# A change to a kernel

A Trainium2 kernel in raw Bass. Each change is traced through the code before it is run; then its result is given, and at the end why.

## The inputs

From the reference program:

~~~python
kernel_name = 'mk_recurrent_d1_jaxref_r2_9564ea'
_drawn_inputs = setup_inputs
def setup_inputs(seed: int=0):
    np.random.seed(seed)
    _w = jnp.asarray
    def _L0_attn_setup():
        import jax, jax.numpy as jnp
        import numpy as np
        D_MODEL = 1024
        N_HEADS = 16
        HEAD_DIM = D_MODEL // N_HEADS
        SCALE = HEAD_DIM ** (-0.5)
        key = jax.random.key(seed)
        ks = jax.random.split(key, 9)
        B, L, D = (4, 2048, D_MODEL)
        s = 1.0 / np.sqrt(D)
        inp = {'x': jax.random.normal(ks[0], (B, L, D), dtype=jnp.float32)}
        inp['Wq'] = jax.random.normal(ks[1], (D, D), dtype=jnp.float32) * s
        inp['bq'] = jnp.zeros((D,), dtype=jnp.float32)
        inp['Wk'] = jax.random.normal(ks[2], (D, D), dtype=jnp.float32) * s
        inp['bk'] = jnp.zeros((D,), dtype=jnp.float32)
        inp['Wv'] = jax.random.normal(ks[3], (D, D), dtype=jnp.float32) * s
        inp['bv'] = jnp.zeros((D,), dtype=jnp.float32)
        inp['Wo'] = jax.random.normal(ks[4], (D, D), dtype=jnp.float32) * s
        inp['bo'] = jnp.zeros((D,), dtype=jnp.float32)
        return inp
    _L0_attn_in = _L0_attn_setup()
    def _L0_ffn_setup():
        import jax, jax.numpy as jnp
        import numpy as np
        E = 8
        K = 2
        CAP = 256
        H = 1024
        F = 4096
        key = jax.random.key(seed)
        ks = jax.random.split(key, 6)
        inp = {'hidden_states': jax.random.normal(ks[0], (2, 512, H), jnp.float32), 'router_w': jax.random.normal(ks[1], (E, H), jnp.float32) * (0.01 / np.sqrt(H)), 'w1': jax.random.normal(ks[2], (F, H), jnp.float32) * (1.0 / np.sqrt(H)), 'b1': jax.random.normal(ks[3], (F,), jnp.float32) * 0.01, 'w2': jax.random.normal(ks[4], (H, F), jnp.float32) * (1.0 / np.sqrt(F)), 'b2': jax.random.normal(ks[5], (H,), jnp.float32) * 0.01}
        return inp
    _L0_ffn_in = _L0_ffn_setup()
    _d = {'L0_attn_x': _L0_attn_in['x'], 'L0_attn_Wq': _L0_attn_in['Wq'], 'L0_attn_bq': _L0_attn_in['bq'], 'L0_attn_Wk': _L0_attn_in['Wk'], 'L0_attn_bk': _L0_attn_in['bk'], 'L0_attn_Wv': _L0_attn_in['Wv'], 'L0_attn_bv': _L0_attn_in['bv'], 'L0_attn_Wo': _L0_attn_in['Wo'], 'L0_attn_bo': _L0_attn_in['bo'], 'L0_ffn_router_w': _L0_ffn_in['router_w'], 'L0_ffn_w1': _L0_ffn_in['w1'], 'L0_ffn_b1': _L0_ffn_in['b1'], 'L0_ffn_w2': _L0_ffn_in['w2'], 'L0_ffn_b2': _L0_ffn_in['b2']}
    _x0 = _d['L0_attn_x']
    _d['L0_attn_x'] = jax.random.normal(jax.random.fold_in(jax.random.key(seed), 1), (4, 1024, 1024), dtype=_x0.dtype)
    del _x0
    return _d
def setup_inputs(seed=0):
    import zlib
    import numpy as np
    out = dict(_drawn_inputs(seed))
    spreads = {'L0_attn_bq': (0.0, 0.432),
     'L0_attn_bk': (0.0, 0.333),
     'L0_attn_bv': (0.0, 0.1),
     'L0_attn_bo': (0.0, 2.0)}
    factors = {'L0_ffn_b1': 8.0, 'L0_ffn_b2': 8.0}
    for name, (base, spread) in spreads.items():
        noise = np.random.default_rng([zlib.crc32(name.encode()), seed]).standard_normal(out[name].shape)
        drawn = base * np.exp(spread * noise) if base else spread * noise
        out[name] = jnp.asarray(drawn.astype(out[name].dtype))
    for name, factor in factors.items():
        out[name] = (out[name] * factor).astype(out[name].dtype)
    return out
~~~

## The kernel

This version passes the check below. Parts that the changes do not touch are left out, as marked.

~~~python
from contextlib import ExitStack
import numpy as np
import concourse.bass as bass
from concourse import mybir
F32 = mybir.dt.float32
F16 = mybir.dt.float16
I32 = mybir.dt.int32
U32 = mybir.dt.uint32
ALU = mybir.AluOpType
ACT = mybir.ActivationFunctionType
AX = mybir.AxisListType
ds = bass.ds
# ... lines 13 to 35 left out
PAIRS = 4
# ... lines 37 to 43 left out
A_OF = {1: "11", 2: "12", 3: "S4", 4: "22", 5: "S1", 6: "S2", 7: "S3"}
B_OF = {1: "11", 2: "21", 3: "22", 4: "T4", 5: "T1", 6: "T2", 7: "T3"}
A_NAMES = ("11", "12", "S2", "S1", "S4", "S3", "22")
# ... lines 47 to 64 left out
def build(nc, x, x_t, w_kv, router, w_up, w_down, b_k, b_v, b_q, b_o, b_1, b_2, out):
# ... lines 66 to 76 left out
    with ExitStack() as ctx:
# ... lines 78 to 95 left out
        acc = arena[:, 0:8192].rearrange("p (t c e) -> p t c e", t=PAIRS, c=4)
# ... lines 97 to 127 left out
        UP_AT = {"11": 0, "12": 1, "22": 2, "S1": 0, "S4": 1, "S2": 2, "S3": 3}
# ... lines 129 to 138 left out
        G_STAGE = {"11": 0, "12": 1, "S4": 1, "22": 2, "21": 3, "S3": 3, "S2": 4, "S1": 5}
# ... lines 140 to 177 left out
        before = xnT_f[:, 13568:13568 + P // 2].bitcast(F16)
# ... lines 179 to 211 left out
        bank = [ctx.enter_context(nc.psum_tensor(f"pair{i}", [P, 2 * BLOCK], F32)) for i in range(4)]
# ... lines 213 to 254 left out
        g_sum, g_hi, g_lo = sem("g_sum"), sem("g_hi"), sem("g_lo")
        down_done, down_added = sem("down_done"), sem("down_added")
# ... lines 257 to 260 left out
        fin_stored = [sem(f"fin_stored{i}") for i in range(PAIRS)]
        block = ctx.enter_context(nc.Block())
        INV_XW = 1.0 / (XS * WS)
        INV_XM = 1.0 / (XS * WM)
        def is_attention(n):
            return n % GROUPS >= FFN_GROUPS
        def attention_quad(k):
            return 4 * (k // (2 * GROUPS)) + k % (2 * GROUPS) - 2 * FFN_GROUPS
        def in_line(k):
            return k % 2 == 1 or k // 2 % GROUPS == 0
        def made(k):
            return ("11", "22", "12", "S2", "S1", "S4", "S3") if in_line(k) else DOWN_A_ORDER
        DOWN_A_ORDER = tuple(DOWN_A)
        def made_count(k, name):
            return 7 * k + made(k).index(name) + 1
        def ended_before(k):
            return k - 1 if k % (2 * GROUPS) and (k % 2 == 0 or k % (2 * GROUPS) == 1) else None
        def f_chunk(k, name):
            w = k // 2 % GROUPS
            w = w if w < FFN_GROUPS else w - FFN_GROUPS
            return 4 * w + 2 * (name[1] == "2") + k % 2
        def slots(k, name):
            at = (k // (2 * GROUPS)) * 2 * BLOCK + (name[0] == "2") * BLOCK
            return slice(at, at + BLOCK)
        def downs_under(n):
            if n % GROUPS == GROUPS - 2:
                return {3: (0,), 4: (1,), 5: (2,), 6: (3,)}
            return {3: (0,), 5: (1,)}
        def downs_in(k):
            if k == 0:
                return 0, (0, 1)
            if k % 2 and k < 2 * GROUPS:
                return (k - 1) // 2, {2 * GROUPS - 1: (4, 5, 6), 2 * GROUPS - 3: ()}.get(k, (2, 3))
            if k == 2 * GROUPS - 2:
                return k // 2 - 1, (2, 3, 4, 5, 6)
            return k // 2 - 1, (4, 5, 6) if 0 < k < 2 * GROUPS else ()
        def behind_adds(k):
            return {2 * FFN_GROUPS: (6,), 2 * GROUPS - 2: (5, 6), 2 * GROUPS - 1: (5, 6)}.get(k, ())
# ... lines 299 to 305 stand in the diff
        def other_bank(k):
            return out_bank(1 - k % 2)
        P7_BANK, P4_BANK = out_bank(2), out_bank(3)
        DOWN_IN_CHAIN = (False, True, True, True, True, False, False)
        def down_banks(j, h):
            return bank[h if DOWN_IN_CHAIN[j] else 2 + h]
        def quad_before(n):
            return 2 * n + (1 if n % GROUPS == GROUPS - 1 else 2)
        def scores(u):
            return bank[2][0:EXPERTS + 1, u * BLOCK:(u + 1) * BLOCK]
        def by_token(u):
            n = (BLOCK // P) * (EXPERTS + 1)
            return bank[0][:, u * BLOCK:u * BLOCK + n].rearrange("p (t e) -> p t e", e=EXPERTS + 1)
        TRANSPOSED, KEPT = (bank[1], bank[3]), (bank[2], bank[3])
        def all_chunks(pair):
            return pair[:, :].rearrange("p (c t) -> p c t", c=CH)
        WKV_BEHIND = ((), (), (0,), (1, 2), (3, 4), (5, 6, 7, 8), (9, 10, 11), (12, 13, 14, 15))
        def read_selected(copy, u, s, pair, at, signal):
            c = slice(4 * (s % 2), 4 * (s % 2) + 4)
            both = bank[pair][:, :].rearrange("p (c w t) -> p c w t", c=4, w=2)
            copy(xT[u][:, s // 2, c, :], both[:, :, 0, :])
            copy(xnT[:, s // 2, c, at], both[:, :, 1, :]).then_inc(signal, 1)
        @block.sync
        def _(sp):
            sp.dma_start(rw_f[:, :, 0:EXPERTS], router).then_inc(router_loaded, 16)
            def load_xt(b, half):
                if b >= 2:
                    sp.wait_ge(scores_done if half else xt_half, b - 1)
                c = slice(CH // 2 * half, CH // 2 * (half + 1))
                sp.dma_start(xt_in[b % 2][:, c, :], x_t[b][:, c, :]).then_inc((xt_late if half else xt_loaded)[b % 2], 16)
            def load_wkv(q):
                if q >= WL:
                    sp.wait_ge(wkv_ready, q - WL + 1)
                sp.dma_start(kv_stage[q], w_kv[q]).then_inc(wkv_loaded[q % WL], 16)
            sp.dma_start(xt_in[0][:, 0:2, :], x_t[0][:, 0:2, :]).then_inc(xt_first, 16)
            sp.dma_start(xt_in[0][:, 2:4, :], x_t[0][:, 2:4, :]).then_inc(xt_loaded[0], 16)
            load_xt(0, 1)
            load_xt(1, 0)
# ... lines 344 to 377 left out
            def load_up_op(a):
# ... lines 379 to 382 left out
                if name[0] == "S":
                    stored(sp, UNITS.index(("up", k, 1)) + 1)
                src = (up_sums if name[0] == "S" else w_up)[k, :, UP_AT[name], :]
                sp.dma_start(up_stage[a % US], src).then_inc(up_loaded[a % US], 16)
            def load_down_op(d):
# ... lines 388 to 391 left out
                if name[0] == "T":
                    stored(sp, UNITS.index(("down", n, 3)) + 1)
# ... lines 394 to 413 left out
            def load_down(n):
                for j in range(7):
                    sp.wait_ge(down_done, 28 * (n - 1) + 4 * j + 4)
# ... lines 417 to 438 left out
            def save_x_sum(i, name):
                sp.wait_ge(xsum_lo, 16)
                sp.dma_start(xop_dram[X_NAMES.index(name)], t_stage[:, i]).then_inc(xsum_saved, 16)
# ... lines 442 to 459 left out
            for n in range(GROUPS - 1):
                for j in range(7):
                    save_up(2 * n + 3, (j,))
                    save_down(n + 1, downs_under(n).get(j, ()))
                if n == 0:
                    sp.wait_ge(down_added, 10)
# ... lines 466 to 469 left out
                elif n < GROUPS - 2:
# ... lines 471 to 478 left out
            for j in range(7):
# ... lines 480 to 486 left out
                for h in (HI, LO):
                    src = (xop_dram[X_NAMES.index(name), :, h] if name[0] == "T"
# ... lines 489 to 494 left out
            load_s(0, range(PAIRS))
            sp.wait_ge(down_added, 14 * (GROUPS - 1))
# ... lines 497 to 503 left out
            for n in range(n0, STEPS):
# ... lines 505 to 511 left out
                else:
                    sp.wait_ge(up_done, 7 * QUADS)
                    sp.wait_ge(s_stored, 128)
                    load_s(1, range(PAIRS))
# ... lines 516 to 518 left out
        def _(pool):
# ... lines 520 to 590 left out
            def save_s(n, sums):
                half = n // GROUPS
                for c, added in sums:
                    pool.wait_ge(down_added, 14 * n + added)
                    tile = HALF_TILES * half + PAIRS * (c // 2)
                    e = slice((c % 2) * BLOCK, (c % 2 + 1) * BLOCK)
                    pool.dma_start(s_dram[tile:tile + PAIRS, :, e].rearrange("t p e -> p t e"), acc[:, :, c, :])\
# ... lines 598 to 603 left out
            for i, n in enumerate((0, 1, 2, 3, 4, 5, 6, 8)):
                if n > FFN_GROUPS - 1:
                    save_s(FFN_GROUPS - 1, FIRST_SUMS + LAST_SUMS)
                for p in range(8):
                    pool.wait_ge(down_done, 28 * n + 4 * min(p, 6) + 4)
# ... lines 609 to 616 left out
            def add_rows(half, i):
                st = HALF_TILES * half + i
                pool.wait_ge(fin_ready, HALF_TILES + LAST_TILES.index(i) + 1 if half else i + 1)
                pool.indirect_dma_start(
                    out, bass.IndirectOffsetOnAxis(ap=meta_s[:, st, 0:1].bitcast(U32), axis=0), fs(i, half), None,
                    bounds_check=TOKENS - 1, oob_is_err=False, compute_op=ALU.add).then_inc(fin_stored[i % PAIRS], 16)
            pool.wait_ge(meta_loaded, 16)
            pool.wait_ge(copied, 16 * 64)
            for i in range(PAIRS):
                add_rows(0, i)
            for i in range(PAIRS, HALF_TILES):
                pool.wait_ge(fin_stored[i - PAIRS], 16)
                pool.dma_start(fs(i, 0), s_dram[i]).then_inc(fs_loaded[i], 16)
            for i in range(PAIRS, HALF_TILES):
# ... lines 631 to 634 left out
            for i in range(PAIRS, HALF_TILES):
# ... lines 636 to 638 left out
            for i in range(PAIRS):
                pool.wait_ge(fin_stored[i], 64)
        @block.scalar
        def _(act):
# ... lines 643 to 735 left out
            def high_down(n, j):
                d = 7 * n + j
                act.wait_ge(down_loaded[d % DS], 16 * (d // DS + 1))
                if n:
                    act.wait_ge(down_done, 28 * (n - 1) + 4 * j + 4)
                    act.wait_ge(down_saved[j], 16 * n)
                elif j == 4:
# ... lines 743 to 749 left out
            def keep_p1(k):
                if k:
                    act.wait_ge(quad_sum, 4 * (k - 1) + 3)
                keep_product(k, 0, copy_a, UP.index(1))
            def keep_p16(k):
                if k:
                    act.wait_ge(quad_sum, 4 * (k - 1) + 2)
                keep_product(k, 1, copy_b, UP.index(6))
            def keep_p165(k):
                act.wait_ge(quad_sum, 4 * k + 1)
                keep_product(k, 2, copy_a, UP.index(5))
            KVQS = [(k, i) for k in range(QUADS) if is_attention(k // 2) for i in range(4)]
            KVQ_HALF = len(KVQS) // HALVES
            def load_kvq(a):
                k, i = KVQS[a]
                if a >= KQ:
                    act.wait_ge(ctx_ready, a - KQ + 1)
                name = VALUES[i]
                act.dma_start(kvq[a % KQ], kvs_dram[f_chunk(k, name), :, slots(k, name)]
                              .rearrange("p (r s) -> p r s", r=2)).then_inc(kvq_loaded[a % KQ], 16)
            def value(k, i):
                name = VALUES[i]
                if name == "21":
                    act.wait_ge(up_done, 7 * k + UP.index(3) + 1)
                    if k:
                        act.wait_ge(g_lo, made_count(k - 1, "S3"))
                    src = chain_bank(k)
                else:
                    act.wait_ge(quad_sum, 4 * k + {"11": 1, "22": 3, "12": 4}[name])
                    src = g_block(name)
                col = f_chunk(k, name)
                if is_attention(k // 2):
                    a = 4 * attention_quad(k) + i
                    to = ("S2", "S1")[i % 2]
                    if i < 2:
                        if k:
                            act.wait_ge(g_lo, made_count(k - 1, to))
                    else:
                        act.wait_ge(phi_ready, a - 1)
                    nc.scalar.activation(g_block(to), src, ACT.Exp, bias=bq_c[:, col:col + 1], scale=INV_XM)
                    nc.scalar.activation(g_block(name), src, ACT.Relu, bias=bq_c[:, col:col + 1], scale=INV_XM)\
                      .then_inc(hidden, 1)
                    ahead = a + KQ - 1
                    if a % KVQ_HALF and ahead // KVQ_HALF == a // KVQ_HALF:
                        load_kvq(ahead)
                else:
                    nc.scalar.activation(g_block(name), src, ACT.Gelu, bias=b1_c[:, col:col + 1], scale=INV_XM)\
                      .then_inc(hidden, 1)
# ... lines 798 to 804 stand in the diff
                    act.wait_ge(hidden, 4 * k + VALUES.index(name) + 1)
                if n:
                    act.wait_ge(down_done, 28 * n if in_line(k) else 28 * (n - 1) + 4 * DOWN_A.index(name) + 4)
                nc.scalar.activation(g_ops[:, A_NAMES.index(name), k % 2, HI, :], g_block(name), ACT.Copy,
                                     scale=CS if is_attention(n) else HS).then_inc(g_hi, 1)
            def gate(half, i):
                act.wait_ge(meta_loaded, 16)
                act.wait_ge(fs_loaded[i], 16 * (half + 1))
                nc.scalar.activation(fs(i, half), fs(i, half), ACT.Silu,
                                     scale=meta_s[:, HALF_TILES * half + i, 1:2].bitcast(F32)).then_inc(gate_ready, 1)
            def gate_weights():
                act.wait_ge(scaled, 1)
                nc.scalar.activation(logits[:, :, :], logits[:, :, :], ACT.Exp)
                nc.scalar.activation(prob[:, :, :], prob[:, :, :], ACT.Exp).then_inc(probs_ready, 1)
            for i in range(16):
                high_x_sum(i)
                if i == 1:
                    gate_weights()
            act.wait_ge(x11_saved, 32)
            for i in range(16, 32):
                if i == 24:
                    act.wait_ge(xraw_saved, 32)
                high_x_sum(i)
                if i >= 20 and i % 2 == 0 and i < 30:
                    high_up(0, (i - 20) // 2)
            act.wait_ge(xsum_done, 32)
            for j in (5, 6):
                high_up(0, j)
            def quad(k):
                half, e = k // (2 * GROUPS), ended_before(k)
                ups = half == 0 and (k == 0 or k % 2 == 1 and k < 2 * GROUPS - 1)
                m, downs = downs_in(k)
                keep_p1(k)
                finishing = k == 2 * GROUPS + 1
                if finishing:
                    for i in range(PAIRS):
                        gate(0, i)
                    keep_p16(k)
                if e is not None:
                    for name in ("S2", "S1", "S4", "S3"):
# ... lines 845 to 869 left out
                    high_up(k + 1, 4)
                if in_line(k):
                    high_g(k, "22")
                for j in set(downs[-2:-1]) - set(behind_adds(k)):
                    high_down(m, j)
                value(k, 2)
                if ups:
                    high_up(k + 1, 5)
                if late:
                    value(k, 3)
                if in_line(k):
                    high_g(k, "12")
                if not late:
                    value(k, 3)
                for j in set(downs[-1:]) - set(behind_adds(k)):
                    high_down(m, j)
                if ups:
                    high_up(k + 1, 6)
                if k == 2 * GROUPS + 2:
                    for i in range(PAIRS, HALF_TILES):
                        gate(0, i)
                if k % (2 * GROUPS) == 2 * FFN_GROUPS - 2:
                    if half == 0:
                        act.wait_ge(sums_stored, 16)
                        act.wait_ge(xsum_done, 24)
                        act.wait_ge(meta_ready, 1)
                    for a in range(KQ):
                        load_kvq(KVQ_HALF * half + a)
            def down(n):
                half = n // GROUPS
                last = n % GROUPS == GROUPS - 1
                k = 2 * n + 2
                ups = half == 0 and not last
                if last:
                    for i in behind_adds(2 * n + 1):
                        high_down(n, i)
                    high_g(2 * n + 1, "S2")
                    for name in ("S1", "S4", "S3"):
# ... lines 908 to 914 stand in the diff
                        high_up(2 * n + 3, j)
                        for i in downs_under(n).get(j, ()):
                            high_down(n + 1, i)
            for half in range(HALVES):
                n0 = half * GROUPS
                quad(2 * n0)
                quad(2 * n0 + 1)
                for n in range(n0, n0 + GROUPS):
                    if n < n0 + GROUPS - 1:
                        quad(2 * n + 2)
                    down(n)
                    if n < n0 + GROUPS - 1:
                        quad(2 * n + 3)
            for i in LAST_TILES:
                gate(1, i)
        @block.vector
        def _(dve):
            scratch = [small[:, 0, n:n + 1] for n in range(TILES)]
            for i, (s, n) in enumerate(((logits_read, 2), (proj_read, 4), (win_stored, 32), (tail_stored, 16),
                         (kv_ready, 2), (stage_dve, 2))):
                nc.vector.memset(scratch[i], 0.0).then_inc(s, n)
            dve.wait_ge(const_ready, 1)
            nc.vector.tensor_copy(iota[:, :], iota_i)
            nc.vector.tensor_copy(ident_f, ident[:, 0:EXPERTS + 1]).then_inc(ident_ready, 1)
            own = Chain(dve, dve_route)
            dve.wait_ge(sums_w_done, 1)
            own.link(nc.vector.tensor_scalar(rw_sum[:, :], bank[3][:, 0:EXPERTS], -1.0 / D, None, ALU.mult))
            def stats_x(u, n, loaded):
                dve.wait_ge(kx_loaded[u], loaded)
                for half in range(2):
                    ins = nc.vector.bn_stats(bn[u][:, half, :], x_in[u][:, half * 512:(half + 1) * 512])
                ins.then_inc(stats_ready, 1)
                dve.wait_ge(stats_ready, n)
                apart(dve)
                nc.vector.bn_aggr(mv[u][:, :], bn[u][:, :, :].rearrange("p a b -> p (a b)")).then_inc(var_ready, 1)
                v, h, a, y = (root[u][:, i:i + 1] for i in range(4))
                dve.wait_ge(var_ready, n)
                apart(dve)
# ... lines 953 to 1180 left out
            def low_down(n, j):
                d = 7 * n + j
                dve.wait_ge(down_hi, d + 1)
                nc.vector.scalar_tensor_tensor(down_ring[:, j, :, LO, :], down_stage[d % DS].rearrange("p (c n) -> p c n", c=2),
                                               WM, down_ring[:, j, :, HI, :], ALU.mult, ALU.subtract).then_inc(down_w[j], 16)
# ... lines 1186 to 1206 left out
            def c11(k):
                dve.wait_ge(up_done, 7 * k + UP.index(2) + 1)
                dve.wait_ge(copy_ready, 3 * k + 1)
                nc.vector.tensor_tensor(in_rows(g_block("11")), copy_a, in_rows(other_bank(k)), ALU.add).then_inc(quad_sum, 1)
            def p167(k):
                dve.wait_ge(up_done, 7 * k + UP.index(7) + 1)
                dve.wait_ge(copy_ready, 3 * k + 2)
                if k:
                    dve.wait_ge(g_lo, made_count(k - 1, "S4"))
                nc.vector.tensor_tensor(in_rows(g_block("12")), copy_b, in_rows(P7_BANK), ALU.add).then_inc(quad_sum, 1)
            def c22(k):
                dve.wait_ge(copy_ready, 3 * k + 3)
                nc.vector.tensor_tensor(in_rows(g_block("22")), copy_a, in_rows(P7_BANK), ALU.add).then_inc(quad_sum, 1)
            def c21(k):
                dve.wait_ge(up_done, 7 * k + UP.index(4) + 1)
                dve.wait_ge(quad_sum, 4 * k + 2)
                nc.vector.tensor_tensor(g_block("12"), g_block("12"), P4_BANK, ALU.add).then_inc(quad_sum, 1)
            def phi(k, i):
                v = g_block(VALUES[i])
                dve.wait_ge(hidden, 4 * k + i + 1)
                nc.vector.scalar_tensor_tensor(v, g_block(("S2", "S1")[i % 2]), 1.0, v, ALU.min, ALU.add).then_inc(phi_ready, 1)
            def times_sums(k, i):
                a = 4 * attention_quad(k) + i
                v = g_block(VALUES[i])
                dve.wait_ge(phi_ready, a + 1)
                dve.wait_ge(kvq_loaded[a % KQ], 16 * (a // KQ + 1))
                nc.vector.scalar_tensor_tensor(in_halves(v), in_halves(v), SCALE, kvq[a % KQ],
                                               ALU.mult, ALU.mult).then_inc(ctx_ready, 1)
            def context(k, i):
                if is_attention(k // 2):
                    phi(k, i)
                    times_sums(k, i)
            def value_ready(k, name):
                i = VALUES.index(name) + 1
                if is_attention(k // 2):
                    dve.wait_ge(ctx_ready, 4 * attention_quad(k) + i)
                else:
                    dve.wait_ge(hidden, 4 * k + i)
            def s3(k):
                value_ready(k, "21")
                nc.vector.tensor_tensor(g_block("S3"), g_block("11"), g_block("21"), ALU.subtract).then_inc(g_sum, 1)
            def s2(k):
                dve.wait_ge(g_sum, 4 * k + 1)
                nc.vector.tensor_tensor(g_block("S2"), g_block("22"), g_block("S3"), ALU.subtract).then_inc(g_sum, 1)
            def s4(k):
                dve.wait_ge(g_sum, 4 * k + 2)
# ... lines 1253 to 1258 stand in the diff
                to = g_ops[:, A_NAMES.index(name), k % 2, :, :]
                nc.vector.scalar_tensor_tensor(to[:, LO, :], g_block(name), CS if is_attention(k // 2) else HS,
                                               to[:, HI, :], ALU.mult, ALU.subtract).then_inc(g_lo, 1)
            def add_down(n, j, h):
                dve.wait_ge(down_done, 28 * n + 4 * j + 2 * h + 2)
                half, w, c = n // GROUPS, n % GROUPS, DOWN_INTO[j]
                to = acc[:, 2 * h:2 * h + 2, c, :]
                src = down_banks(j, h)[:, :].rearrange("p (t e) -> p t e", t=2)
                if w in (0, FFN_GROUPS) and j in (0, 2, 3, 4):
                    if w:
                        dve.wait_ge(s_stored, 64 * half + 64)
                    elif half == 0:
                        dve.wait_ge(xsum_saved, 64)
                    else:
                        dve.wait_ge(fin_ready, PAIRS if c < 2 else HALF_TILES)
                    dve.wait_ge(row_loaded, 32 * half + (32 if w else 16))
                    scale = 1.0 / ((CS if w else HS) * WM)
                    bias = b_row[:, (c % 2) * BLOCK:(c % 2 + 1) * BLOCK].unsqueeze(1).to_broadcast((P, 2, BLOCK))
                    ins = nc.vector.scalar_tensor_tensor(to, src, scale, bias, ALU.mult, ALU.add)
                else:
                    dve.wait_ge(down_added, 14 * n + 2 * j + h - 1)
                    scale = 1.0 / ((CS if is_attention(n) else HS) * WM)
# ... lines 1281 to 1288 stand in the diff
            def result(half, i, part=None):
                if half:
                    dve.wait_ge(gate_ready, HALF_TILES + LAST_TILES.index(i) + 1)
                    dve.wait_ge(down_added, last_at(4 if i < PAIRS else 5 if part == 1 else 6, i % PAIRS) + 1)
                else:
                    dve.wait_ge(gate_ready, i + 1)
                    dve.wait_ge(down_added, 14 * (GROUPS - 1) + (14 if i >= PAIRS else 10))
                row = acc[:, i % PAIRS, 2 * (i // PAIRS):2 * (i // PAIRS) + 2, :].rearrange("p c e -> p (c e)")
                at = slice(0, D) if part is None else slice(part * BLOCK, (part + 1) * BLOCK)
                ins = nc.vector.tensor_tensor(fs(i, half)[:, at], fs(i, half)[:, at], row[:, at], ALU.mult)
                if part != 1:
                    ins.then_inc(fin_ready, 1)
            def quad(k):
                half, e = k // (2 * GROUPS), ended_before(k)
                ups = half == 0 and (k == 0 or k % 2 == 1 and k < 2 * GROUPS - 1)
                m, downs = downs_in(k)
                last = k % (2 * GROUPS) == 2 * GROUPS - 1
# ... lines 1306 to 1313 stand in the diff
                if e is not None:
                    low_g(e, "S4")
                    low_g(e, "S3")
                if ups:
                    low_up(k + 1, 0)
                context(k, 0)
                if ups:
                    low_up(k + 1, 1)
                p167(k)
                finishing = k == 2 * GROUPS + 1
                if finishing:
                    result(0, 0)
                if ups:
                    low_up(k + 1, 2)
                for j in downs[:-3]:
                    low_down(m, j)
                if in_line(k):
                    low_g(k, "11")
                if ups:
                    low_up(k + 1, 3)
                c22(k)
                if finishing:
                    result(0, 1)
                for j in downs[-3:-2]:
                    low_down(m, j)
                context(k, 1)
                if ups:
                    low_up(k + 1, 4)
                c21(k)
                if finishing:
                    result(0, 2)
                if in_line(k):
                    low_g(k, "22")
                for j in set(downs[-2:-1]) - set(behind_adds(k)):
                    low_down(m, j)
                context(k, 2)
                if ups:
                    low_up(k + 1, 5)
                if not last:
                    context(k, 3)
                if finishing:
                    result(0, 3)
                if in_line(k):
                    low_g(k, "12")
                for j in set(downs[-1:]) - set(behind_adds(k)):
                    low_down(m, j)
                if ups:
                    low_up(k + 1, 6)
            def down(n):
                half = n // GROUPS
                last = n % GROUPS == GROUPS - 1
                k = 2 * n + 2
                ups = half == 0 and not last
                for j in range(7):
                    add_down(n, j, 0)
                    low = {3: (0, 1), 4: (2, 3), 5: (4,), 6: (5,)}.get(j, ()) if n == GROUPS else (j - 1,) if j else ()
# ... lines 1370 to 1382 stand in the diff
                        s2(k)
                    if ups:
                        low_up(2 * n + 3, j)
                        for i in downs_under(n).get(j, ()):
                            low_down(n + 1, i)
                if not last:
                    low_g(k, DOWN_A[6])
# ... lines 1390 to 1436 stand in the diff
                quad(2 * n0 + 1)
                for n in range(n0, n0 + GROUPS):
                    if n < n0 + GROUPS - 1:
                        quad(2 * n + 2)
                        down(n)
                        quad(2 * n + 3)
                    else:
                        last_down(n)
        @block.tensor
        def _(pe):
            mm = nc.tensor.matmul
            pe.wait_ge(const_ready, 1)
            pe.wait_ge(router_loaded, 16)
            for c in range(CH):
                ins = mm(bank[3][:, 0:EXPERTS], ones_f, rw_f[:, c, 0:EXPERTS], start=(c == 0), stop=(c == CH - 1))
            ins.then_inc(sums_w_done, 1)
            pe.wait_ge(ident_ready, 1)
            def scores_by_expert(u, chunks):
                for c in chunks:
                    ins = mm(scores(u), rw_f[:, c, :], xt_in[u][:, c, :], start=(c == 0), stop=(c == CH - 1))
                return ins
            def second_half(u, loaded, chunks):
                pe.wait_ge(xt_late[u], 16 * loaded)
                return scores_by_expert(u, chunks)
            def scores_by_token(u, b):
                pe.wait_ge(scores_read, b + 1)
                pe.wait_ge(logits_read, b + 1)
                for i in range(BLOCK // P):
                    ins = mm(by_token(u)[:, i, :],
                             by_expert[u][0:EXPERTS + 1, i * P:(i + 1) * P], ident_f[0:EXPERTS + 1, :],
                             start=True, stop=True)
                ins.then_inc(logits_done, 1)
            def block_scores(u, b, loaded):
                pe.wait_ge(xt_loaded[u], 16 * loaded)
                scores_by_expert(u, range(CH // 4))
                scores_by_token(1 - u, b - 1)
                scores_by_expert(u, range(CH // 4, CH // 2)).then_inc(xt_half, 1)
            pe.wait_ge(xt_first, 16)
# ... lines 1475 to 1651 left out
            def down_tile(n, j, t, chunks=(0, 1)):
                for c in chunks:
                    for i, (a, b) in enumerate(PASSES):
                        ins = mm(down_banks(j, t // 2)[:, (t % 2) * BLOCK:(t % 2 + 1) * BLOCK],
                                 g_ops[:, A_NAMES.index(DOWN_A[j]), c, a, t * P:(t + 1) * P], down_ring[:, j, c, b, :],
                                 start=(DOWN_STARTS[j] and c == 0 and i == 0), stop=(c == 1 and i == 2),
                                 skip_group_check=True)
                if 1 in chunks:
                    ins.then_inc(down_done, 1)
            def quad_read(n, t):
                k = quad_before(n)
                if t < 2:
                    if t == k % 2:
                        pe.wait_ge(hidden, 4 * k + 4)
                    else:
                        pe.wait_ge(quad_sum, 4 * k + 1)
                else:
                    pe.wait_ge(quad_sum, 4 * k + t + 1)
            def first_chunks(n):
                for j in range(2):
                    pe.wait_ge(down_w[j], 16 * (n + 1))
                    pe.wait_ge(g_lo, made_count(2 * n, DOWN_A[j]))
                    if j == 0:
                        pe.wait_ge(down_added, 14 * n)
                    for t in range(PAIRS):
                        if j:
                            quad_read(n, t)
                        down_tile(n, j, t, (0,))
            def down(n):
                ends = n % GROUPS == GROUPS - 1
                if ends:
                    first_chunks(n)
                for j in range(7):
                    pe.wait_ge(down_w[j], 16 * (n + 1))
                    pe.wait_ge(g_lo, made_count(2 * n + 1, DOWN_A[j]))
                    for t in range(PAIRS):
                        e = 14 * n + 2 * j + t // 2
                        if t % 2 == 0 and j not in (1, 5) and e >= 2:
                            pe.wait_ge(down_added, e - 1)
                        if j == 1 and not ends:
                            quad_read(n, t)
                        down_tile(n, j, t, (1,) if ends and j < 2 else (0, 1))
            def last_down():
                first_chunks(LAST)
                for h in range(2):
                    for j in range(7):
                        pe.wait_ge(down_w[j], 16 * (LAST + 1))
# ... lines 1699 to 1705 stand in the diff
                quad(2 * n0)
                quad(2 * n0 + 1)
                for n in range(n0, n0 + GROUPS):
                    if n < n0 + GROUPS - 1:
                        quad(2 * n + 2)
                    if n < LAST:
                        down(n)
                    else:
                        last_down()
                    if n < n0 + GROUPS - 1:
                        quad(2 * n + 3)
def kernel(L0_attn_x, L0_attn_Wq, L0_attn_bq, L0_attn_Wk, L0_attn_bk, L0_attn_Wv, L0_attn_bv, L0_attn_Wo,
           L0_attn_bo, L0_ffn_router_w, L0_ffn_w1, L0_ffn_b1, L0_ffn_w2, L0_ffn_b2):
    import concourse.bacc as bacc
    from concourse.bass_utils import run_bass_kernel_spmd
    def rows_in(w):
        return np.asarray(w).T.reshape(-1, P, w.shape[0])
    def up_weights(w):
        a = rows_in(w).reshape(2, 4, P, -1, 2, 2, P).transpose(3, 5, 4, 0, 2, 1, 6).reshape(-1, 2, 2, P, BLOCK)
        return np.stack([a[:, 0, 0], a[:, 0, 1], a[:, 1, 1], a[:, 1, 0]], axis=2)
    def down_weights(w):
        b = rows_in(w).reshape(-1, 2, 2, P, 2, BLOCK)
        return np.concatenate([b[:, 0, :, :, 0], b[:, 0, :, :, 1], b[:, 1, :, :, 1], b[:, 1, :, :, 0]], axis=1)\
            .transpose(0, 2, 1, 3)
    def columns(b):
        return np.asarray(b).reshape(-1, P).T
    arrays = {
        "x": np.asarray(L0_attn_x).reshape(TOKENS, D),
        "x_t": np.asarray(L0_attn_x).reshape(TOKEN_BLOCKS, BLOCK, CH, P).transpose(0, 3, 2, 1),
        "w_kv": np.concatenate([rows_in(L0_attn_Wk), rows_in(L0_attn_Wv)]),
        "router": rows_in(L0_ffn_router_w).transpose(1, 0, 2),
        "w_up": np.concatenate([up_weights(L0_ffn_w1), up_weights(L0_attn_Wq)]),
        "w_down": np.concatenate([down_weights(L0_ffn_w2), down_weights(L0_attn_Wo)]),
        "b_k": np.asarray(L0_attn_bk).reshape(1, D), "b_v": np.asarray(L0_attn_bv).reshape(1, D),
        "b_q": columns(L0_attn_bq), "b_o": np.asarray(L0_attn_bo).reshape(1, D),
        "b_1": columns(L0_ffn_b1), "b_2": np.asarray(L0_ffn_b2).reshape(1, D),
    }
    arrays = {n: np.ascontiguousarray(a) for n, a in arrays.items()}
    nc = bacc.Bacc("TRN2", target_bir_lowering=False, num_devices=1)
# ... lines 1745 to 1749 left out
~~~

## The check

Each version is built for the chip and then run in the instruction-level simulator with its race detector on. The run must end, and the outputs must be finite and agree with the reference within bounds. A version can fail by a data race, a semaphore race, a deadlock, NaN or inf, wrong values, a read of memory that it has not written, or a refusal by the build. The simulator fills memory that was never written with NaN and refuses most reads of bytes that still belong to an earlier tile.

## Change 1, to the kernel above

~~~diff
--- before.py
+++ after.py
@@ -299,7 +299,8 @@
         VALUES = ("11", "22", "12", "21")
         LAST = STEPS - 1
         def last_at(j, t):
-            return 14 * LAST + 14 * (t // 2) + 2 * j + t % 2
+            return 14 * LAST + 14 * (t // 2) + 2 * LAST_ADDS.index(j) + t % 2
+        LAST_ADDS = (1, 2, 0, 3, 4, 5, 6)
         LAST_TILES = (0, 1, 4, 5, 2, 3, 6, 7)
         def chain_bank(k):
             return out_bank(k % 2)
@@ -798,7 +799,7 @@
             def high_g(k, name):
                 n = k // 2
                 if name[0] == "S":
-                    act.wait_ge(g_sum, 4 * k + ("S3", "S2", "S4", "S1").index(name) + 1)
+                    act.wait_ge(g_sum, 4 * k + ("S3", "S2", "S1", "S4").index(name) + 1)
                 elif is_attention(n):
                     act.wait_ge(ctx_ready, 4 * attention_quad(k) + VALUES.index(name) + 1)
                 else:
@@ -908,7 +909,7 @@
                         high_g(2 * n + 1, name)
                 for j in range(7):
                     if not last:
-                        for i in behind_adds(k)[j:j + 1]:
+                        for i in behind_adds(k)[j - 2:j - 1] if j >= 2 else ():
                             high_down(n, i)
                         high_g(k, DOWN_A[j])
                     if ups:
@@ -1253,6 +1254,7 @@
                 dve.wait_ge(g_lo, made_count(k, "12"))
                 nc.vector.tensor_tensor(g_block("S4"), g_block("12"), g_block("S2"), ALU.subtract).then_inc(g_sum, 1)
             def s1(k):
+                dve.wait_ge(g_sum, 4 * k + 2)
                 nc.vector.tensor_tensor(g_block("S1"), g_block("S2"), g_block("11"), ALU.add).then_inc(g_sum, 1)
             def low_g(k, name):
                 dve.wait_ge(g_hi, made_count(k, name))
@@ -1281,8 +1283,8 @@
                     ins = nc.vector.scalar_tensor_tensor(to, src, scale, to, ALU.mult, ALU.add)
                 ins.then_inc(down_added, 1)
             def last_add(j, t):
-                dve.wait_ge(down_done, 14 * LAST + last_at(j, t) + 1)
-                dve.wait_ge(down_added, last_at(j, t) - 1 if j else 14 * LAST)
+                dve.wait_ge(down_done, 28 * LAST + 14 * (t // 2) + 2 * j + t % 2 + 1)
+                dve.wait_ge(down_added, last_at(j, t) - 1)
                 to = acc[:, t, DOWN_INTO[j], :]
                 nc.vector.scalar_tensor_tensor(to, down_banks(j, t // 2)[:, (t % 2) * BLOCK:(t % 2 + 1) * BLOCK], 1.0 / (CS * WM),
                                                to, ALU.mult, ALU.add).then_inc(down_added, 1)
@@ -1306,8 +1308,8 @@
                 if e is not None:
                     s3(e)
                     s2(e)
+                    s1(e)
                     s4(e)
-                    s1(e)
                     low_g(e, "S2")
                     low_g(e, "S1")
                 c11(k)
@@ -1370,13 +1372,13 @@
                     for i in () if last else low:
                         low_g(k, DOWN_A[i])
                         if i == 0:
+                            s1(k)
                             s4(k)
-                            s1(k)
                     add_down(n, j, 1)
                     if n == GROUPS and j < 2:
                         for i in range(PAIRS + 2 * j, PAIRS + 2 * j + 2):
                             result(0, i)
-                    for i in behind_adds(k)[j:j + 1]:
+                    for i in behind_adds(k)[j - 2:j - 1] if j >= 2 else ():
                         low_down(n, i)
                     if j == (2 if n == GROUPS else 0) and not last:
                         s3(k)
@@ -1390,47 +1392,51 @@
             def last_down(n):
                 half, e = n // GROUPS, 2 * n + 1
                 phi(e, 3)
-                for at in range(14):
-                    if half:
-                        j, h = at % 7, at // 7
-                        if at == 0:
-                            times_sums(e, 3)
-                            s3(e)
-                        last_add(j, 2 * h)
-                        if at == 0:
-                            s2(e)
-                        if at == 13:
-                            result(half, 6, 0)
-                        last_add(j, 2 * h + 1)
-                        if at == 0:
-                            low_g(e, "S2")
-                        if at == 12:
-                            result(half, 6, 1)
-                            result(half, 7, 1)
-                    else:
-                        j, h = at // 2, at % 2
-                        if at == 0:
-                            times_sums(e, 3)
-                            s3(e)
-                        add_down(n, j, h)
-                        for i in behind_adds(e)[at - 4:at - 3] if at >= 4 else ():
-                            low_down(n, i)
-                    if at == 0:
-                        if not half:
-                            s2(e)
-                    elif at == 1:
-                        if not half:
-                            low_g(e, "S2")
-                        s4(e)
-                        s1(e)
-                        low_g(e, "S1")
-                    elif at < 4:
-                        low_g(e, ("S4", "S3")[at - 2])
-                    if half:
-                        for i in {5: (0,), 8: (1,), 9: (4,), 10: (5,), 11: (2,), 12: (3,), }.get(at, ()):
-                            result(half, i)
-                if half:
-                    result(half, 7, 0)
+                times_sums(e, 3)
+                s3(e)
+                s2(e)
+                if half == 0:
+                    add_down(n, 0, 0)
+                    low_g(e, "S2")
+                    add_down(n, 0, 1)
+                    add_down(n, 1, 0)
+                    s1(e)
+                    add_down(n, 1, 1)
+                    low_g(e, "S1")
+                    s4(e)
+                    for j in range(2, 7):
+                        add_down(n, j, 0)
+                        if j < 4:
+                            low_g(e, ("S4", "S3")[j - 2])
+                            low_down(n, behind_adds(e)[j - 2])
+                        add_down(n, j, 1)
+                    return
+                last_add(1, 0)
+                low_g(e, "S2")
+                last_add(1, 1)
+                s1(e)
+                last_add(2, 0)
+                low_g(e, "S1")
+                last_add(2, 1)
+                last_add(0, 0)
+                last_add(0, 1)
+                s4(e)
+                for j in range(3, 7):
+                    for t in range(2):
+                        last_add(j, t)
+                    if j < 5:
+                        low_g(e, ("S4", "S3")[j - 3])
+                finished = {1: (0,), 2: (1,), 0: (4,), 3: (5,), 4: (2,), 5: (3,)}
+                for j in LAST_ADDS:
+                    for t in range(2, PAIRS):
+                        last_add(j, t)
+                        if j == 6:
+                            result(half, PAIRS + t, 0)
+                    for i in finished.get(j, ()):
+                        result(half, i)
+                    if j == 5:
+                        for i in (6, 7):
+                            result(half, i, 1)
             for half in range(HALVES):
                 n0 = half * GROUPS
                 quad(2 * n0)
@@ -1699,7 +1705,7 @@
                         pe.wait_ge(g_lo, made_count(2 * LAST + 1, DOWN_A[j]))
                         for t in (2 * h, 2 * h + 1):
                             if j in (2, 3, 4, 6):
-                                pe.wait_ge(down_added, last_at(j, t) - 1)
+                                pe.wait_ge(down_added, last_at(j - 1, t) + 1)
                             down_tile(LAST, j, t, (0, 1) if j > 1 else (1,))
             for half in range(HALVES):
                 n0 = half * GROUPS
~~~

### Trace

1. The diff in order.
- `last_at` counts by `LAST_ADDS = (1, 2, 0, 3, 4, 5, 6)`; it feeds waits on `down_added`.
- `high_g` (scalar) takes `g_sum` thresholds in the order S3, S2, S1, S4.
- Scalar `down` moves the `behind_adds` `high_down` from j = 0, 1 to j = 2, 3.
- `s1` gains a wait on `g_sum` 4k+2.
- `last_add` spells out its `down_done` count and waits `last_at - 1` for every j.
- Vector `quad` and `down` call `s1` before `s4`; `low_down` moves like `high_down`.
- `last_down` is rewritten for both halves.
- PE `last_down` waits `last_at(j - 1, t) + 1`.

2. `g_sum`. Every visible call order is now s3, s2, s1, s4: `quad`, `down`, both halves of `last_down`. For k = 5 the counts are 21, 22, 23, 24; `high_g` waits 21 for S3, 22 for S2, 23 for S1, 24 for S4. They agree. All increments come from one engine in order, so no threshold is met by a different sum.

3. Does `s1` read S2 before it lands? The Trainium skill (VectorE page) states that a same-engine read after write is not made safe by the drain. The added `dve.wait_ge(g_sum, 4 * k + 2)` is exactly S2's count. Block 11 was finished before `s3`, whose `value_ready(k, "21")` waits on the fourth value. `s1` writes block S1; in attention its earlier reader is `phi(k, 3)`, and `times_sums` waits `phi_ready` before `s3`. `s4` overwrites "12", and keeps its `g_lo` wait for "12". Closed.

4. Which operand does each down product use? `DOWN_A` is left out. The order consistent with the printed lines is 12, 11, S2, S1, S4, S3, 22: `s4` sits right after `low_g(k, DOWN_A[0])` and waits on "12"; chain banks hold j = 1..4; bias goes on at j = 0, 2, 3, 4; results complete at j = 4, 5, 6. Destinations are then c = 0, 0, 2, 3, 1, 3, 2. This is an inference from printed lines.

5. Last step, counts. PE increments `down_done` per tile by h, j, t. `28 * LAST + 14 * (t // 2) + 2 * j + t % 2 + 1` gives +1 for (0, t0), +3 for (1, t0), +15 for (0, t2). It matches the PE order and equals the old expression. `down_added`: emitted adds in half h are 1, 2, 0, 3, 4, 5, 6, two tiles each, both in the unrolled part and in `for j in LAST_ADDS`. So (1, t0) brings 14L+1, (0, t1) 14L+6, (6, t1) 14L+14, (1, t2) 14L+15. These equal `last_at + 1`.

6. Do accumulator updates keep their order? `last_add(0, 0)` waits 14L+3 and its predecessor into c = 0, (1, 0), is 14L+1. `last_add(0, 1)` waits 14L+4, predecessor 14L+2. `last_add(2, 0)` waits 14L+1, covering the previous step's j = 6 adds into c = 2 (at most 14L). `last_add(1, 0)` waits only 14L-1, but c = 0 was last written by j = 1 of the previous step, at count 14(L-1)+4. j = 5 into c = 3 and j = 6 into c = 2 follow their partners by several adds. Ordered.

7. PSUM in the last step. Tile j = 2 t0 accumulates into bank[0] after `last_at(1, 0) + 1` = 14L+1, so P1 has been read. j = 3 waits 14L+3, j = 4 waits 14L+7. The new danger is j = 0, read late out of bank[2], which j = 5 restarts without a wait. PE passed j = 4's wait of 14L+7 first, and (0, t0), (0, t1) are 14L+5 and 14L+6. So that read is over. j = 6 waits `last_at(5, t) + 1`. h = 1 is the same on bank[1] and bank[3], with 14 added. The two t values lie in different 2 KiB banks.

8. Does half 1 of `last_down` hang? `last_add(1, 0)` needs PE j = 0, 1 with 12 and 11, made earlier. `low_g S2` needs `high_g S2` (`g_sum` 4e+2, issued). `last_add(2, 0)` needs S2 and 14L+1: both issued. `low_g S1` follows `s1`. j = 3 needs S1, issued. `s4` precedes the j = 3 adds; `low_g S4` comes before the j = 4 adds; `low_g S3` before j = 5. j = 6 needs 22, made earlier. No cycle.

9. Half 0, n = GROUPS-1. add(0, 0) and add(1, 0) need 12 and 11. add(2, 0) comes after `low_g` S2 and S1, add(3, 0) after S4, add(4, 0) after S3. `low_down(n, 5)` and `(n, 6)` follow scalar `high_down`s issued before `high_g S2`, and precede add(5, 0), whose PE tiles need `down_w[5]`. No cycle.

10. Results. `finished` yields 0, 1, 4, 5, 2, 3, then part 1 of 6 and 7, then part 0 of 6 and 7: equal to `LAST_TILES`. `result(0)` waits `last_at(4, 0) + 1` = 14L+9, issued; `result(4)` waits 14L+13, issued in half h = 0; `result(2)` waits 14L+23, after the h = 1 j = 4 adds; `result(6, 0)` waits `last_at(6, 2) + 1`, just issued. `gate_ready` comes from scalar gates placed after the last `high_g`, none waiting on these adds in printed lines.

11. Moved `behind_adds`. For k = 2·GROUPS-2 the pair (5, 6) goes to j = 2 and 3 on both engines, ahead of `high_down(n+1, 0)` at j = 3 in each loop body, so the d order of `down_hi` holds. For k = 2·FFN_GROUPS, item 6 lands at j = 2, before j = 3. PE needs `down_w[5]` only at its j = 5, whereas `low_down(n, 5)` follows add(2, 1). The slice with j = 2 is `[0:1]`, j = 3 `[1:2]`; later slices are empty.

12. Could the sync queue now block? For k = 2·GROUPS-2, `low_up(2n+3, 0..2)` now run before `low_down(n, 6)`. If their loads stood on the sync queue behind the save of that down block, there would be a cycle. The save and load order and the staging depth are left out, so this stays undecided; the printed `save_up`/`save_down` loop shows no such cycle.

13. Other waits on `down_added` in printed lines concern step 0 and half 0, whose add order is unchanged. The riskiest new access is the late j = 0 read of bank[2] before j = 5, closed by the j = 4 wait on 14L+7. The residual risk is the hidden load order. The forecast is a pass.

Verdict before the run: it passes the check (chance of passing: 82 in 100).

### Result

The version passed the check.

## Why change 1 passed

A near version failed with a data race:

~~~text
PsumBankConflict: PSUM bank conflict (core 0): DVE READ(pair0) and the earlier PE WRITE(pair0) both use PSUM bank 0, partitions 0-31, and nothing orders them: the earlier instruction is PE instruction #9157 and engine DVE is only synchronized with PE instructions through #9151.
Prior Instruction I-18854 :  PE Matmult out=[dt.float32@pair0_set:[[1024, 128], [1, 512]]] in=[dt.float16@arena_set+56320:[[67584, 128], [1, 512]], dt.float16@arena_set+34304:[[67584, 128], [1, 128]]] start_tensor_calc=False stop_tensor_calc=True tile_size=(128, 128) tile_position=(0, 0)  update:S[down_done]++1
[cut]
~~~

From that version to this one:

~~~diff
--- before.py
+++ after.py
@@ -1284,5 +1284,5 @@
                 ins.then_inc(down_added, 1)
             def last_add(j, t):
-                dve.wait_ge(down_done, 14 * LAST + last_at(j, t) + 1)
+                dve.wait_ge(down_done, 28 * LAST + 14 * (t // 2) + 2 * j + t % 2 + 1)
                 dve.wait_ge(down_added, last_at(j, t) - 1)
                 to = acc[:, t, DOWN_INTO[j], :]
~~~

The place most easily broken is the new read order against the unchanged write order. PE still finishes tiles in the order of `for j in range(7)`, while DVE now starts with product 1. In `last_add` the `down_done` count must therefore follow PE order, and `28 * LAST + 14 * (t // 2) + 2 * j + t % 2 + 1` does: 28·LAST+3 for (1, 0).

The near version took it from `last_at`, which counts by `LAST_ADDS`, so (1, 0) waited only 28·LAST+1, the end of product 0, tile 0. Each of these tiles is three matmuls (chunk 1 alone), which fits the message: synchronized through #9151, two tiles short of #9157, the `stop_tensor_calc=True` matmul of product 1, tile 0, in `pair0`. The message does not name j and t, so the pair is likely. (2, 0) was short too: 28·LAST+3 against 28·LAST+5; not run as a separate failure.

In the old kernel `last_at` used plain `j`, so the same wait was right. Two code rules decide: a count must match the incrementing engine's order, and a reader of a bank on another engine must be ordered after the last write before it in that bank and quadrant. The Trainium skill's PSUM page adds that a TensorE write and a VectorE read in one bank and quadrant collide.

In the other direction `pe.wait_ge(down_added, last_at(j - 1, t) + 1)` holds PE back.

On a chip. No chip run of this version is shown, and a pass in the simulator leaves that open.

The trace in hindsight. The forecast was right. Step 5 decided it: it recounted `down_done` in PE order (+1, +3, +15) and `down_added` in add order. Step 7 closed reuse, with 14·LAST+7 above the reads at +5 and +6.

Step 13 is false in "Other waits on `down_added` in printed lines concern step 0 and half 0": `first_chunks(LAST)` waits `14 * n` with n = LAST, and PE `down` and `add_down` wait at steps of both halves. Those thresholds still match their adds.

Step 4 inferred the left-out `DOWN_A` and `DOWN_INTO`, and step 6 rested on it. Step 12's doubt about the hidden load order is settled for the simulator by the pass.

To carry over. When a consumer's order is changed but the producer's is not, recount each wait in the order of the engine that increments that semaphore. One index helper cannot serve both counts.
